# A change to a kernel

A Trainium2 kernel in raw Bass. Each change is traced through the code before it is run; then its result is given, and at the end why.

## The kernel

This version passes the check below. Parts that the changes do not touch are left out, as marked.

~~~python
from contextlib import ExitStack, contextmanager
import numpy as np
import concourse.bass as bass
from concourse import mybir
F32 = mybir.dt.float32
I32 = mybir.dt.int32
U16 = mybir.dt.uint16
BF16 = mybir.dt.bfloat16
ALU = mybir.AluOpType
ACT = mybir.ActivationFunctionType
AX = mybir.AxisListType
P = 128
D = 128
H = 4
C = D // H
ED = 4
FF = 4 * D
G = 8
GR = G * P
# ... lines 20 to 22 left out
MSG = D + H2
ROW0 = MSG + H2
DV = D + H
# ... lines 26 to 30 left out
def at_least(eng, sem, value):
    if isinstance(value, int) and value <= 0:
        return
    eng.wait_ge(sem, value)
def hold(eng, sem):
    eng.sem_inc(sem, 1)
# ... lines 37 to 49 left out
    def __init__(self, eng, sem, base=0):
        self.eng, self.sem, self.base, self.k = eng, sem, base, 0
# ... lines 52 to 59 left out
def build(nc, x, src, dst, ea, ln1g, ln1b, wq, bq, wk, bk, wv, bv, we, wskip, bskip, wbeta,
          ln2g, ln2b, w1, b1, w2, b2, wl, bl, out):
    N, E = x.shape[0], src.shape[0]
    NGN = -(-N // GR)
    NGE = -(-E // GR)
    TE, EP = NGE * G, NGE * GR
    HI = N // P + 1
# ... lines 67 to 72 stand in the diff
    def dram(name, shape, dt=F32):
        return nc.dram_tensor(name, shape, dt, kind="Internal").ap()
    dst_pad = dram("dst_pad", [EP + 2], I32)
    src_pad = dram("src_pad", [EP], I32)
    ea_pad = dram("ea_pad", [EP, ED])
    dst16 = dram("dst16", [EP], U16)
    pen_f = dram("pen_f", [EP])
    pen_b = dram("pen_b", [EP])
    through_d = dram("through_d", [TE])
# ... lines 82 to 87 stand in the diff
    dinv_d = dram("dinv_d", [HI * P])
    with ExitStack() as top:
        def sb(name, shape, dt=F32, ctx=top):
            return ctx.enter_context(nc.sbuf_tensor(name, shape, dt))
        def sem(name, ctx=top):
            return ctx.enter_context(nc.semaphore(name))
# ... lines 94 to 103 left out
        held = sem("held")
        ident = sb("ident", [P, P])
# ... lines 106 to 112 left out
        stats = sb("stats", [P, NGN, 4, G])
# ... lines 114 to 117 left out
        wsk_t = sb("wsk_t", [P, D + 1])
        w1_t = sb("w1_t", [P, FF])
# ... lines 120 to 126 left out
        b1_col = sb("b1_col", [P, 4])
        ones3 = sb("ones3", [3, P], BF16)
        b2_parts = sb("b2_parts", [3, 4 * D], BF16)
# ... lines 130 to 134 left out
        through = sb("through", [P, TE])
        node_row = sb("node_row", [P, NGN, G], I32)
        dinv = sb("dinv", [P, NGN, G])
        with phase() as (ctx, t, s):
# ... lines 139 to 188 left out
            WAYS, ZA = 4, 7
# ... lines 190 to 477 left out
        with phase() as (ctx, t, s):
            ps = lambda name: ctx.enter_context(nc.psum_tensor(name, [P, 512], F32))
            zs, zd = t("zs", [P, 2, G, D]), t("zd", [P, 2, G, D])
            at_s, at_d = t("at_s", [P, 2, G], I32), t("at_d", [P, 2, G], I32)
            z_t = t("z_t", [P, 2, 4, P])
# ... lines 483 to 487 left out
            v_sb = t("v_sb", [P, 2, G, DV])
            penf_sb, penb_sb = t("penf_sb", [G * H, 2, P]), t("penb_sb", [G * H, 2, P])
            dst_sb = t("dst_sb", [P, 2, GR], U16)
            run_max, seg_max = t("run_max", [G * H, P]), t("seg_max", [G * H, P])
            below, weight = t("below", [G * H, P]), t("weight", [G * H, P])
            msgs = t("msgs", [P, 2, G, MSG])
            same = t("same", [P, 2, G, P])
            is_lo, is_hi = t("is_lo", [P, 2, G, P], BF16), t("is_hi", [P, 2, G, HI], BF16)
            rows_sb = t("rows_sb", [P, 2, G, ROW0])
# ... lines 497 to 502 stand in the diff
            turned, z_copied, projected, valued, q_ready, scored, v_copied = (s(n) for n in ("turned", "z_copied", "projected", "valued", "q_ready", "scored", "v_copied"))
            meta_ready, ea_turned, ea_ready, alpha_ready, alpha_turned = (s(n) for n in ("meta_ready", "ea_turned", "ea_ready", "alpha_ready", "alpha_turned"))
# ... lines 505 to 510 stand in the diff
            rest, mixed3 = t("bias_rest", [3, D]), t("mixed3", [3, D])
            zeroed, wea1_done, wea1_set, wea_done, e0_step = s("zeroed"), s("wea1_done"), s("wea1_set"), s("wea_done"), s("e0_step")
            block = nc.Block()
            with block:
                @block.gpsimd
                def _(pool):
                    def index(g, slot, use):
                        for u in range(4):
                            at_least(pool, gathered[slot][u], 64 * use)
                        nc.gpsimd.tensor_copy(at_s[:, slot], src_col[:, bass.ds(g * G, G)]).then_inc(at_ready, 1)
# ... lines 521 to 538 left out
                    pipeline(pool, NGE, 2, half)
                @block.sync
                def _(sp):
# ... lines 542 to 547 stand in the diff
                            at_least(sp, scanned, 3 * (g - 1))
                            hold(sp, held)
                            for to, of in ((penf_sb, pen_f), (penb_sb, pen_b)):
                                rows = of[bass.ds(g * GR, GR)].rearrange("(t e) -> t e", t=G).unsqueeze(1).broadcast_to([G, H, P])
                                sp.dma_start(to[:, slot], rows).then_inc(pen_in[slot], 16)
                        if old:
                            g, slot, use = old
                            sp.wait_ge(sums_copied, 4 * g + 4)
# ... lines 556 to 567 stand in the diff
                        hold(pe, held)
# ... lines 569 to 578 stand in the diff
                        pe.wait_ge(ea_ready, g + 1)
                        at_least(pe, scored, 4 * g + u - 1)
                        for k in range(2):
                            q, key = (p_qk[u % 2][:, (2 * k + j) * D:(2 * k + j + 1) * D] for j in range(2))
                            t_.matmul(q, z_t[:, u % 2, 2 + k], wq_t[:], start=True, stop=True)
                            t_.matmul(key, z_t[:, u % 2, k], wkv_t[:, 0:D], start=True, stop=False)
# ... lines 585 to 590 stand in the diff
                            last = t_.matmul(val, ea_tr[:, slot], wea[:, 2 * u + k, D:D + DV], start=False, stop=True)
                        last.then_inc(valued, 1)
                    def count(g, slot, use, u):
                        pe.wait_ge(counted, 4 * g + u + 1)
                        for k in (2 * u, 2 * u + 1):
                            first = isinstance(g, int) and g == 0 and k == 0
# ... lines 597 to 605 left out
                    def half(new, old):
                        if new:
                            turn_ea(*new)
                            turn(*new, 0)
                        if old:
                            pe.wait_ge(alpha_ready, old[0] + 1)
# ... lines 612 to 617 stand in the diff
                            count(*old, 0)
                            pe.wait_ge(weighted, old[0] + 1)
                            hold(pe, held)
# ... lines 621 to 643 stand in the diff
                def _(act):
                    a = nc.scalar
# ... lines 646 to 656 stand in the diff
                    def half(new, old):
                        if new:
                            g, slot, use = new
                            act.wait_ge(ea_turned, g + 1)
                            a.activation(ea_tr[:, slot], p_ea, ACT.Copy).then_inc(ea_ready, 1)
                            copy_z(*new, 0)
                        if old:
                            g, slot, use = old
                            act.wait_ge(scanned, 3 * g + 3)
# ... lines 666 to 671 stand in the diff
                            act.wait_ge(back_turned, g + 1)
                            at_least(act, summed, 4 * (g - 1))
                            a.activation(msgs[:, slot, :, DV:MSG], p_back[:, 0:G * H].rearrange("p (t h) -> p t h", t=G), ACT.Copy).then_inc(weights_ready, 1)
                            at_least(act, stored[slot], 16 * use)
                            a.activation(rows_sb[:, slot, :, MSG:ROW0].rearrange("p t (n h) -> p t n h", n=2),
# ... lines 677 to 682 stand in the diff
                                copy_v(*new, u + 1)
                            if old:
# ... lines 685 to 690 stand in the diff
                        act.dma_start(wea1[ED:ED + 1, n * D:(n + 1) * D], bkv[0:1, n, :]).then_inc(wea1_done, 16)
# ... lines 692 to 694 left out
                    pipeline(act, NGE, 2, half)
# ... lines 696 to 781 left out
        with phase() as (ctx, t, s):
# ... lines 783 to 805 left out
            with block:
# ... lines 807 to 870 left out
                def _(dve):
# ... lines 872 to 932 left out
                    v.tensor_tensor(joined[:, :, 0:MSG], joined[:, :, 0:MSG], part[:], ALU.add).then_inc(joined_s, 1)
        with phase() as (ctx, t, s):
            ps = lambda name: ctx.enter_context(nc.psum_tensor(name, [P, 512], F32))
            WAYS = 4
# ... lines 937 to 949 stand in the diff
            norm2 = t("norm2", [P, 2, 2, G])
            norm3 = t("norm3", [P, 2, 5, G])
# ... lines 952 to 969 stand in the diff
                pipeline(eng, NGN, 6, split, WAYS)
            block = nc.Block()
            with block:
                @block.sync
                def _(sp):
                    def half(load, prep, gating, mlp, ending, last):
                        if load:
                            g, slot, use, ring, lap = load
                            at_least(sp, S["xxl_ready"], g - WAYS + 1)
# ... lines 979 to 984 stand in the diff
                                sp.wait_ge(x1_out[1 - slot], 16 * ((g - 1) // 2 + 1))
                            sp.wait_ge(S["y_ready"], 2 * g + 2)
                            hold(sp, held)
                            rows = bass.ds(first_row(g), GR)
                            sp.dma_start(x1_table[rows, :].rearrange("(p t) d -> p t d", t=G), x1_sb[:, slot]).then_inc(x1_out[slot], 16)
                        if last:
# ... lines 991 to 993 left out
                            sp.wait_ge(S["h2_ready"], g + 1)
# ... lines 995 to 1001 left out
                def _(pool):
# ... lines 1003 to 1006 left out
                    def half(load, prep, gating, mlp, ending, last):
                        if load:
                            g, slot, use, ring, lap = load
                            at_least(pool, agg_in[ring], 16 * G * lap)
                            nc.gpsimd.tensor_copy(at_n[:, ring], node_row[:, bass.ds(g, 1), :].rearrange("p a t -> p (a t)")).then_inc(S["at_ready"], 1)
                            at_least(pool, S["base_ready"], g - WAYS + 1)
                            pool.wait_ge(S["at_ready"], g + 1)
                            hold(pool, held)
                            gather(ring, range(G))
                        if gating:
# ... lines 1017 to 1022 stand in the diff
                            pool.wait_ge(S["var3"], g + 1)
                            at_least(pool, S["h2_ready"], g - 1)
                            nc.gpsimd.tensor_tensor(norm3[:, slot, 0], var3[:], half_neg[:, 0:G], ALU.pow).then_inc(S["rstd3"], 1)
                    flow(pool, half)
                @block.tensor
                def _(pe):
# ... lines 1029 to 1096 stand in the diff
                    a = nc.scalar
                    def h_of(g, slot, use, ring, lap, tiles):
                        if 0 in tiles:
# ... lines 1100 to 1106 stand in the diff
                            last.then_inc(S["h_ready"], 1)
# ... lines 1108 to 1127 stand in the diff
                            at_least(act, h2_out[slot], 16 * use)
                        for k in tiles:
                            last_ = a.activation(h2_sb[:, slot, k, 0:D], x1_sb[:, slot, k], ACT.Relu, bias=norm3[:, slot, 3, k:k + 1], scale=norm3[:, slot, 2, k:k + 1])
# ... lines 1131 to 1145 stand in the diff
                            for c in range(4):
# ... lines 1147 to 1162 stand in the diff
                def _(dve):
                    v = nc.vector
                    def evacuate(g, slot, use, ring, q):
                        if q == 0:
                            at_least(dve, x1_out[slot], 16 * use)
                            at_least(dve, S["h2_ready"], g - 1)
                        dve.wait_ge(S["f2_done"], 2 * g + q + 1)
                        dve.wait_ge(S["xxl_ready"], g + 1)
                        v.tensor_tensor(x1_sb[:, slot, 4 * q:4 * q + 4].rearrange("p a b -> p (a b)"), p_f2[q][:, :],
                                        x_xl[:, ring, 4 * q:4 * q + 4].rearrange("p a b -> p (a b)"), ALU.add).then_inc(S["y_ready"], 1)
# ... lines 1173 to 1210 stand in the diff
                            v.tensor_scalar(gate_1[:], gate_e[:], 1.0, None, ALU.add).then_inc(S["gates"], 1)
                            dve.wait_ge(S["gates"], 3 * g + 1)
                            v.reciprocal(gate[:], gate_1[:]).then_inc(S["gates"], 1)
                            dve.wait_ge(S["gates"], 3 * g + 2)
                            v.tensor_scalar(stay[:], gate[:], -1.0, 1.0, ALU.mult, ALU.add).then_inc(S["gates"], 1)
                            dve.wait_ge(S["gates"], 3 * g + 3)
                            v.tensor_tensor(keep[:], recip[:, slot], stay[:].unsqueeze(2).broadcast_to([P, G, H]), ALU.mult).then_inc(S["keep_ready"], 1)
                            dve.wait_ge(S["keep_ready"], 2 * g + 1)
                            v.tensor_tensor(base[:].rearrange("p t (h c) -> p t h c", h=H), agg[:, ring, :, 0:D].rearrange("p t (h c) -> p t h c", h=H),
                                            keep[:].unsqueeze(3).broadcast_to([P, G, H, C]), ALU.mult).then_inc(S["keep_ready"], 1)
                            dve.wait_ge(S["keep_ready"], 2 * g + 2)
# ... lines 1222 to 1231 stand in the diff
                                last_ = v.bn_stats(six2[:, k], x_l[:, slot, k])
                            last_.then_inc(S["bn2"], 1)
                            dve.wait_ge(S["bn2"], 2 * g + 1)
                            hold(dve, held)
                            for k in range(G):
                                last_ = v.bn_aggr(mv2[:, k], six2[:, k])
                            last_.then_inc(S["bn2"], 1)
# ... lines 1239 to 1241 left out
                        if ending:
                            g, slot, use, ring, lap = ending
                            dve.wait_ge(S["y_ready"], 2 * g + 2)
                            for k in range(G):
                                last_ = v.bn_stats(six3[:, k], x1_sb[:, slot, k])
                            last_.then_inc(S["bn3"], 1)
                        if gating:
                            g, slot, use, ring, lap = gating
# ... lines 1250 to 1255 stand in the diff
                            hold(dve, held)
                            for k in range(G):
                                last_ = v.bn_aggr(mv3[:, k], six3[:, k])
                            last_.then_inc(S["bn3"], 1)
                            dve.wait_ge(S["bn3"], 2 * g + 2)
                            at_least(dve, S["rstd3"], g)
                            v.tensor_scalar(var3[:], mv3[:, :, 1], EPS, None, ALU.add).then_inc(S["var3"], 1)
                        if mlp:
                            g, slot, use, ring, lap = mlp
# ... lines 1265 to 1269 left out
                            v.scalar_tensor_tensor(norm3[:, slot, 1], mv3[:, :, 0], -1.0, norm3[:, slot, 0], ALU.mult, ALU.mult).then_inc(S["norm3s"], 1)
                            v.tensor_copy(norm3[:, slot, 4], dinv[:, bass.ds(g, 1)].rearrange("p a t -> p (a t)")).then_inc(S["norm3s"], 1)
                            dve.wait_ge(S["norm3s"], 2 * g + 2)
                            v.tensor_copy(stats2[:, bass.ds(g, 1)].rearrange("p a b c -> p (a b) c"), norm3[:, slot, 0:2])
                            v.tensor_tensor(norm3[:, slot, 2:4], norm3[:, slot, 0:2], norm3[:, slot, 4].unsqueeze(1).broadcast_to([P, 2, G]), ALU.mult).then_inc(S["norm3_ready"], 1)
                    flow(dve, half)
        with phase() as (ctx, t, s):
# ... lines 1277 to 1280 left out
            rows_sb = t("rows_sb1", [P, 2, G, ROW1])
            p_sum = [ctx.enter_context(nc.psum_tensor(f"p_sum1{n}", [P, 512], F32)) for n in range(4)]
            gathered = [[s(f"e1_gathered{a}{b}") for b in range(4)] for a in range(2)]
            dst_in, stored = ([s(f"e1_{n}{a}") for a in range(2)] for n in ("dst_in", "stored"))
            at_ready, dst_ready, same_ready, summed, sums_copied = (s("e1_" + n) for n in ("at_ready", "dst_ready", "same_ready", "summed", "sums_copied"))
# ... lines 1286 to 1451 left out
                        nc.gpsimd.tensor_copy(at_n[:, slot], node_row[:, bass.ds(g, 1), :].rearrange("p a t -> p (a t)")).then_inc(S["at_ready"], 1)
# ... lines 1453 to 1512 left out
                            v.tensor_copy(norm[:, slot], stats2[:, bass.ds(g, 1)].rearrange("p a b c -> p (a b) c")).then_inc(S["tab_ready"], 1)
                            v.tensor_copy(dinv_g[:, slot], dinv[:, bass.ds(g, 1)].rearrange("p a t -> p (a t)")).then_inc(S["tab_ready"], 1)
# ... lines 1515 to 1557 left out
~~~

## The check

Each version is built for the chip and then run in the instruction-level simulator with its race detector on. The run must end, and the outputs must be finite and agree with the reference within bounds. A version can fail by a data race, a semaphore race, a deadlock, NaN or inf, wrong values, a read of memory that it has not written, or a refusal by the build. The simulator fills memory that was never written with NaN and refuses most reads of bytes that still belong to an earlier tile.

## Change 1, to the kernel above

~~~diff
--- before.py
+++ after.py
@@ -67,6 +67,7 @@
     RB = max(r for r in range(1, P + 1) if TE % r == 0)
     NB = TE // RB
     HB = -(-HI // P)
+    assert NGN == NGE
     assert N >= 3 * GR and NGE >= 4 and E % 16 == 0 and N < 65536 and TE <= 512 and HI <= 512
     def first_row(g):
         return N - GR if isinstance(g, int) and g == NGN - 1 else g * GR
@@ -82,6 +83,7 @@
     z_table = dram("z_table", [N + 1, D])
     rows0 = dram("rows0", [EP + 1, ROW0])
     rows1 = dram("rows1", [EP + 1, ROW1])
+    skip_table = dram("skip_table", [N, D + 1])
     x1_table = dram("x1_table", [N, D])
     h2_table = dram("h2_table", [N, ROW1])
     node_row_d = dram("node_row_d", [HI * P], I32)
@@ -497,6 +499,9 @@
             p_tr = [ps("p_tr0"), ps("p_tr1")]
             p_qk = [ps("p_qk0"), ps("p_qk1")]
             p_v, p_small, p_sum, p_deg = ps("p_v"), ps("p_small"), ps("p_sum"), ps("p_deg")
+            p_skip = p_v[:, 0:2 * (D + 1)]
+            zn, zn_t = t("zn", [P, 2, G, D]), t("zn_t", [P, 2, 2, P])
+            skip_sb = t("skip_sb", [P, 2, G, D + 1])
             p_alpha, p_back, p_ea = p_small[0:G * H, 0:P], p_small[:, P:P + 2 * G * H], p_small[:, 256:256 + P]
             gathered = [[s(f"gathered{a}{b}") for b in range(4)] for a in range(2)]
             dst_in, pen_in, stored = ([s(f"{n}{a}") for a in range(2)] for n in ("e0_dst_in", "e0_pen_in", "e0_stored"))
@@ -505,6 +510,8 @@
             scanned, weighted, back_turned, weights_ready = (s(n) for n in ("scanned", "weighted", "back_turned", "weights_ready"))
             same_ready, msg_ready, summed, sums_copied, prod_ready, counted = (s(n) for n in ("same_ready", "msg_ready", "summed", "sums_copied", "prod_ready", "counted"))
             at_ready, deg_done = s("at_ready"), s("deg_done")
+            zn_in, skip_out = ([s(f"e0_{n}{a}") for a in range(2)] for n in ("zn_in", "skip_out"))
+            node_turned, node_copied, node_skipped, skip_kept = (s(n) for n in ("node_turned", "node_copied", "node_skipped", "skip_kept"))
             wea1 = t("wea1", [META, D + DV])
             wea_wa = t("wea_wa", [META, D])
             part1, part2, part3 = (t(f"bias_part{n}", [3, D], BF16) for n in range(3))
@@ -542,6 +549,10 @@
                     def half(new, old):
                         if new:
                             g, slot, use = new
+                            at_least(sp, node_turned, 4 * (g - 1))
+                            hold(sp, held)
+                            rows = z_table[bass.ds(first_row(g), GR), :].rearrange("(p t) d -> p t d", t=G)
+                            sp.dma_start(zn[:, slot], rows).then_inc(zn_in[slot], 16)
                             at_least(sp, same_ready, 4 * (g - 1))
                             hold(sp, held)
                             sp.dma_start(dst_sb[:, slot], dst16[bass.ds(g * GR, GR)].unsqueeze(0).broadcast_to([P, GR])).then_inc(dst_in[slot], 16)
@@ -556,12 +567,34 @@
                             hold(sp, held)
                             rows = rows0[bass.ds(g * GR, GR), :].rearrange("(t p) c -> p t c", p=P)
                             sp.dma_start(rows, rows_sb[:, slot]).then_inc(stored[slot], 16)
+                            if isinstance(g, int) and g == NGN - 1:
+                                sp.wait_ge(skip_out[1 - slot], 16 * ((g - 1) // 2 + 1))
+                            sp.wait_ge(skip_kept, 4 * g + 4)
+                            hold(sp, held)
+                            rows = skip_table[bass.ds(first_row(g), GR), :].rearrange("(p t) d -> p t d", t=G)
+                            sp.dma_start(rows, skip_sb[:, slot]).then_inc(skip_out[slot], 16)
                     pipeline(sp, NGE, 2, half)
                     for n in range(2):
                         sp.wait_ge(stored[n], 16 * ((NGE - n + 1) // 2))
+                        sp.wait_ge(skip_out[n], 16 * ((NGE - n + 1) // 2))
                 @block.tensor
                 def _(pe):
                     t_ = nc.tensor
+                    def turn_nodes(g, slot, use, n):
+                        if n == 0:
+                            pe.wait_ge(zn_in[slot], 16 * (use + 1))
+                        at_least(pe, node_copied, 4 * g + n)
+                        hold(pe, held)
+                        for k in range(2):
+                            last = t_.transpose(p_tr[1][:, k * P:(k + 1) * P], zn[:, slot, 2 * n + k], ident[:])
+                        last.then_inc(node_turned, 1)
+                    def skips(g, slot, use, n):
+                        pe.wait_ge(node_copied, 4 * g + n + 1)
+                        pe.wait_ge(v_copied, 4 * g + n + 1)
+                        hold(pe, held)
+                        for k in range(2):
+                            last = t_.matmul(p_skip[:, k * (D + 1):(k + 1) * (D + 1)], zn_t[:, n % 2, k], wsk_t[:], start=True, stop=True)
+                        last.then_inc(node_skipped, 1)
                     def turn_ea(g, slot, use):
                         pe.wait_ge(meta_ready, 2 * g + 2)
                         at_least(pe, weights_ready, 2 * g - 2)
@@ -569,10 +602,10 @@
                         t_.transpose(p_ea, metag[:, slot].rearrange("p t j -> p (t j)"), ident[:]).then_inc(ea_turned, 1)
                     def turn(g, slot, use, u):
                         pe.wait_ge(gathered[slot][u], 64 * (use + 1))
-                        at_least(pe, z_copied, 4 * g + u - 1)
+                        at_least(pe, z_copied, 4 * g + u)
                         for j, z in enumerate((zs, zd)):
                             for k in range(2):
-                                last = t_.transpose(p_tr[u % 2][:, (2 * j + k) * P:(2 * j + k + 1) * P], z[:, slot, 2 * u + k], ident[:])
+                                last = t_.transpose(p_tr[0][:, (2 * j + k) * P:(2 * j + k + 1) * P], z[:, slot, 2 * u + k], ident[:])
                         last.then_inc(turned, 1)
                     def project(g, slot, use, u):
                         pe.wait_ge(z_copied, 4 * g + u + 1)
@@ -585,6 +618,7 @@
                             last = t_.matmul(key, ea_tr[:, slot], wea[:, 2 * u + k, 0:D], start=False, stop=True)
                         last.then_inc(projected, 1)
                         at_least(pe, v_copied, 4 * g + u)
+                        at_least(pe, skip_kept, 4 * g + u)
                         for k in range(2):
                             val = p_v[:, k * DV:(k + 1) * DV]
                             t_.matmul(val, z_t[:, u % 2, k], wkv_t[:, D:D + DV], start=True, stop=False)
@@ -612,6 +646,7 @@
                             pe.wait_ge(ea_ready, old[0] + (2 if new else 1))
                             t_.transpose(p_alpha, alpha[:, old[1]].rearrange("p t h -> p (t h)"), ident[:]).then_inc(alpha_turned, 1)
                         if new:
+                            turn_nodes(*new, 0)
                             turn(*new, 1)
                             project(*new, 0)
                         if old:
@@ -621,23 +656,31 @@
                             t_.transpose(p_back[:, 0:G * H], weight[:], ident[0:G * H, 0:G * H])
                             t_.transpose(p_back[:, G * H:2 * G * H], seg_max[:], ident[0:G * H, 0:G * H]).then_inc(back_turned, 1)
                         if new:
+                            skips(*new, 0)
+                            turn_nodes(*new, 1)
                             turn(*new, 2)
                             project(*new, 1)
                         if old:
                             count(*old, 1)
                             add_up(*old, 0)
                         if new:
+                            skips(*new, 1)
+                            turn_nodes(*new, 2)
                             turn(*new, 3)
                             project(*new, 2)
                         if old:
                             count(*old, 2)
                             add_up(*old, 1)
                         if new:
+                            skips(*new, 2)
+                            turn_nodes(*new, 3)
                             project(*new, 3)
                         if old:
                             count(*old, 3)
                             add_up(*old, 2)
                             add_up(*old, 3)
+                        if new:
+                            skips(*new, 3)
                     pe.wait_ge(wea_done, 16 * G)
                     pipeline(pe, NGE, 2, half)
                 @block.scalar
@@ -646,11 +689,20 @@
                     def copy_z(g, slot, use, u):
                         act.wait_ge(turned, 4 * g + u + 1)
                         at_least(act, valued, 4 * g + u - 1)
-                        a.activation(z_t[:, u % 2].rearrange("p a b -> p (a b)"), p_tr[u % 2][:, :], ACT.Copy).then_inc(z_copied, 1)
+                        a.activation(z_t[:, u % 2].rearrange("p a b -> p (a b)"), p_tr[0][:, :], ACT.Copy).then_inc(z_copied, 1)
                     def copy_v(g, slot, use, u):
                         act.wait_ge(valued, 4 * g + u + 1)
                         at_least(act, msg_ready, 4 * g + u - 7)
                         a.activation(v_sb[:, slot, 2 * u:2 * u + 2], p_v[:, 0:2 * DV].rearrange("p (t c) -> p t c", t=2), ACT.Copy).then_inc(v_copied, 1)
+                    def copy_nodes(g, slot, use, n):
+                        act.wait_ge(node_turned, 4 * g + n + 1)
+                        at_least(act, node_skipped, 4 * g + n - 1)
+                        a.activation(zn_t[:, n % 2].rearrange("p a b -> p (a b)"), p_tr[1][:, 0:2 * P], ACT.Copy, bias=1.0).then_inc(node_copied, 1)
+                    def keep_skip(g, slot, use, n):
+                        act.wait_ge(node_skipped, 4 * g + n + 1)
+                        if n == 0:
+                            at_least(act, skip_out[slot], 16 * use)
+                        a.activation(skip_sb[:, slot, 2 * n:2 * n + 2], p_skip.rearrange("p (t c) -> p t c", t=2), ACT.Copy).then_inc(skip_kept, 1)
                     def copy_sums(g, slot, use, u):
                         act.wait_ge(summed, 4 * g + u + 1)
                         a.activation(rows_sb[:, slot, 2 * u:2 * u + 2, 0:MSG], p_sum[:, 0:2 * MSG].rearrange("p (t c) -> p t c", t=2), ACT.Copy).then_inc(sums_copied, 1)
@@ -666,6 +718,7 @@
                             at_least(act, back_turned, g)
                             a.activation(weight[:], below[:], ACT.Exp, scale=SCALE).then_inc(weighted, 1)
                         if new:
+                            copy_nodes(*new, 0)
                             copy_z(*new, 1)
                             copy_v(*new, 0)
                         if old:
@@ -677,6 +730,9 @@
                                          p_back[:, G * H:2 * G * H].rearrange("p (t h) -> p t h", t=G).unsqueeze(2).broadcast_to([P, G, 2, H]),
                                          ACT.Copy).then_inc(weights_ready, 1)
                         for u in (0, 1, 2):
+                            if new:
+                                keep_skip(*new, u)
+                                copy_nodes(*new, u + 1)
                             if new and u < 2:
                                 copy_z(*new, u + 2)
                             if new:
@@ -685,6 +741,8 @@
                                 copy_sums(*old, u)
                         if old:
                             copy_sums(*old, 3)
+                        if new:
+                            keep_skip(*new, 3)
                     act.wait_ge(zeroed, 2)
                     for n in range(2):
                         act.dma_start(wea1[0:ED, n * D:(n + 1) * D], we_sb[:]).then_inc(wea1_done, 16)
@@ -937,13 +995,13 @@
             x_sb = t("xb", [P, WAYS, G, D])
             agg = t("agg", [P, WAYS, G, ROW0])
             at_n = t("at_n", [P, WAYS, G], I32)
-            norm = t("normb", [P, WAYS, 4, G])
-            h_sb, z_sb = t("hb", [P, WAYS, G, D]), t("zb", [P, G, D])
-            z_t = t("ztb", [P, 2, 4, P])
+            norm = t("normb", [P, WAYS, 2, G])
+            h_sb, skip_sb = t("hb", [P, WAYS, G, D]), t("skipb", [P, WAYS, G, D + 1])
             den, recip = t("den", [P, G, H]), t("recip", [P, 2, G, H])
-            wa_prod, wa_sum = t("wa_prod", [P, G, H]), t("wa_sum", [P, 2, G])
+            wa_prod, wa_sum = t("wa_prod", [P, G, H]), t("wa_sum", [P, G])
             keep, base = t("keep", [P, G, H]), t("base", [P, G, D])
-            logit, gate_e, gate_1, gate, stay = (t(n, [P, G]) for n in ("logit", "gate_e", "gate_1", "gate", "stay"))
+            logit = t("logit", [P, 2, G])
+            gate_e, gate_1, gate, stay = (t(n, [P, G]) for n in ("gate_e", "gate_1", "gate", "stay"))
             x_l, x_xl = t("x_l", [P, 2, G, D]), t("x_xl", [P, WAYS, G, D])
             six2, mv2, var2 = t("six2", [P, G, 6]), t("mv2", [P, G, 2]), t("var2", [P, G])
             six3, mv3, var3 = t("six3", [P, G, 6]), t("mv3", [P, G, 2]), t("var3", [P, G])
@@ -952,18 +1010,15 @@
             z2, z2_t = t("z2", [P, G, D]), t("z2_t", [P, 2, 4, P])
             act1 = t("act1", [P, 2, 4, 4 * P])
             x1_sb, h2_sb = t("x1b", [P, 2, G, D]), t("h2b", [P, 2, G, ROW1])
-            p_t = ps("p_t")
-            p_skip = [ps(f"p_skip{n}") for n in range(3)]
-            p_f1 = [ps("p_f10"), ps("p_f11")]
+            p_t = [ps("p_t0"), ps("p_t1")]
+            p_f1 = [ps(f"p_f1{n}") for n in range(4)]
             p_f2 = [ps("p_f20"), ps("p_f21")]
             S = {n: s("b_" + n) for n in (
-                "at_ready tab_ready h_ready z_ready zt_turned zt_copied skipped logit_ready recips wa_ready "
+                "at_ready tab_ready h_ready logit_ready recips wa_ready "
                 "gate_exp gates keep_ready base_ready xl_ready bn2 var2 rstd2 norm2_ready "
-                "z2_ready z2_turned z2_copied f1_done f1_copied f2_done y_ready xxl_ready bn3 var3 rstd3 norm3s norm3_ready h2_ready").split()}
-            x_in, agg_in = ([s(f"b_{n}{a}") for a in range(WAYS)] for n in ("x_in", "agg_in"))
+                "z2_ready z2_more z2_turned z2_copied f1_done f1_copied f2_done y_ready xxl_ready bn3 var3 rstd3 norm3s norm3_ready h2_ready").split()}
+            x_in, skip_in, agg_in = ([s(f"b_{n}{a}") for a in range(WAYS)] for n in ("x_in", "skip_in", "agg_in"))
             x1_out, h2_out = ([s(f"b_{n}{a}") for a in range(2)] for n in ("x1_out", "h2_out"))
-            def skip_of(k):
-                return p_skip[k // 3][:, k % 3 * (D + 1):(k % 3 + 1) * (D + 1)]
             def flow(eng, half):
                 def split(*groups):
                     half(*[(v[0], v[1] % 2, 2 * v[2] + v[1] // 2, v[1], v[2]) if v else None for v in groups])
@@ -979,6 +1034,8 @@
                             hold(sp, held)
                             rows = x[bass.ds(first_row(g), GR), :].rearrange("(p t) d -> p t d", t=G)
                             sp.dma_start(x_sb[:, ring], rows).then_inc(x_in[ring], 16)
+                            rows = skip_table[bass.ds(first_row(g), GR), :].rearrange("(p t) d -> p t d", t=G)
+                            sp.dma_start(skip_sb[:, ring], rows).then_inc(skip_in[ring], 16)
                         if ending:
                             g, slot, use, *_ = ending
                             if isinstance(g, int) and g == NGN - 1:
@@ -1017,6 +1074,7 @@
                             g, slot, use, *_ = gating
                             pool.wait_ge(S["var2"], g + 1)
                             at_least(pool, S["z2_ready"], 2 * (g - 1))
+                            at_least(pool, S["z2_more"], g - 1)
                             nc.gpsimd.tensor_tensor(norm2[:, slot, 0], var2[:], half_neg[:, 0:G], ALU.pow).then_inc(S["rstd2"], 1)
                         if ending:
                             g, slot, use, *_ = ending
@@ -1029,68 +1087,35 @@
                     t_ = nc.tensor
                     def turn_z2(g, slot, q):
                         pe.wait_ge(S["z2_ready"], 2 * g + q + 1)
-                        at_least(pe, S["z2_copied"], 2 * g + q)
-                        if q == 0:
-                            at_least(pe, S["zt_copied"], min(2 * g + 4, 2 * NGN) if isinstance(g, int) else 2 * g + 4)
-                        hold(pe, held)
+                        if q == 1:
+                            pe.wait_ge(S["z2_more"], g + 1)
+                        at_least(pe, S["z2_copied"], 2 * (g - 1) + q + 1)
                         for k in range(4):
-                            last = t_.transpose(p_t[:, k * P:(k + 1) * P], z2[:, 4 * q + k], ident[:])
+                            last = t_.transpose(p_t[q][:, k * P:(k + 1) * P], z2[:, 4 * q + k], ident[:])
                         last.then_inc(S["z2_turned"], 1)
-                    def turn_z(g, slot, q):
-                        pe.wait_ge(S["z_ready"], 2 * g + q + 1)
-                        at_least(pe, S["zt_copied"], 2 * g + q)
-                        if q == 0:
-                            at_least(pe, S["z2_copied"], 2 * g - 2)
-                        hold(pe, held)
-                        for k in range(4):
-                            last = t_.transpose(p_t[:, k * P:(k + 1) * P], z_sb[:, 4 * q + k], ident[:])
-                        last.then_inc(S["zt_turned"], 1)
-                    def skips(g, q):
-                        pe.wait_ge(S["zt_copied"], 2 * g + q + 1)
-                        if q == 0:
-                            at_least(pe, S["xl_ready"], g)
-                        hold(pe, held)
-                        for k in range(4 * q, 4 * q + 4):
-                            last = t_.matmul(skip_of(k), z_t[:, q, k % 4], wsk_t[:], start=True, stop=True)
-                        last.then_inc(S["skipped"], 1)
                     def up(g, q):
                         pe.wait_ge(S["z2_copied"], 2 * g + q + 1)
                         for c in range(4):
-                            at_least(pe, S["f1_copied"], 8 * g + 4 * q + c - 1)
-                            t_.matmul(p_f1[c % 2][:, :], w1_t[:, c * P:(c + 1) * P], z2_t[:, q].rearrange("p a b -> p (a b)"),
+                            at_least(pe, S["f1_copied"], 8 * g + 4 * q + c - 3)
+                            t_.matmul(p_f1[c][:, :], w1_t[:, c * P:(c + 1) * P], z2_t[:, q].rearrange("p a b -> p (a b)"),
                                       start=True, stop=True).then_inc(S["f1_done"], 1)
-                    def down(g, q, tiles):
-                        if 0 in tiles:
-                            at_least(pe, S["y_ready"], 2 * (g - 1) + q + 1)
-                            pe.wait_ge(S["f1_copied"], 8 * g + 4 * q + 4)
-                            hold(pe, held)
-                            t_.matmul(p_f2[q][:, :], ones3[:], b2_parts[:], start=True, stop=False)
-                        for k in tiles:
+                    def down(g, q):
+                        at_least(pe, S["y_ready"], 2 * (g - 1) + q + 1)
+                        pe.wait_ge(S["f1_copied"], 8 * g + 4 * q + 4)
+                        hold(pe, held)
+                        t_.matmul(p_f2[q][:, :], ones3[:], b2_parts[:], start=True, stop=False)
+                        for k in range(4):
                             for c in range(4):
                                 last = t_.matmul(p_f2[q][:, k * D:(k + 1) * D], act1[:, q, c, k * P:(k + 1) * P], w2_t[:, c], start=False, stop=(k == 3 and c == 3))
-                        if 3 in tiles:
-                            last.then_inc(S["f2_done"], 1)
+                        last.then_inc(S["f2_done"], 1)
                     def half(load, prep, gating, mlp, ending, last):
                         if mlp:
-                            turn_z2(mlp[0], mlp[1], 0)
-                        if gating:
-                            skips(gating[0], 0)
-                        if mlp:
-                            turn_z2(mlp[0], mlp[1], 1)
-                        if gating:
-                            skips(gating[0], 1)
-                        if mlp:
-                            up(mlp[0], 0)
-                            up(mlp[0], 1)
-                            down(mlp[0], 0, range(4))
-                        if prep:
-                            turn_z(prep[0], prep[1], 0)
-                        if mlp:
-                            down(mlp[0], 1, range(2))
-                        if prep:
-                            turn_z(prep[0], prep[1], 1)
-                        if mlp:
-                            down(mlp[0], 1, range(2, 4))
+                            for q in range(2):
+                                turn_z2(mlp[0], mlp[1], q)
+                            for q in range(2):
+                                up(mlp[0], q)
+                            for q in range(2):
+                                down(mlp[0], q)
                     flow(pe, half)
                 @block.scalar
                 def _(act):
@@ -1100,7 +1125,6 @@
                             act.wait_ge(x_in[ring], 16 * (lap + 1))
                             act.wait_ge(S["tab_ready"], g + 1)
                             at_least(act, S["base_ready"], g - WAYS + 1)
-                            at_least(act, S["z_ready"], 2 * (g - WAYS + 1))
                         for k in tiles:
                             last = a.activation(h_sb[:, ring, k], x_sb[:, ring, k], ACT.Relu, bias=norm[:, ring, 1, k:k + 1], scale=norm[:, ring, 0, k:k + 1])
                         if G - 1 in tiles:
@@ -1108,20 +1132,16 @@
                     def z2_of(g, slot, ring, q):
                         act.wait_ge(S["norm2_ready"], g + 1)
                         at_least(act, S["z2_turned"], 2 * (g - 1) + q + 1)
-                        for k in range(4 * q, 4 * q + 4):
+                        for k in range(4 * q, 4 * q + 4 - q):
                             last = a.activation(z2[:, k], x_l[:, slot, k], ACT.Identity, bias=norm2[:, slot, 1, k:k + 1], scale=norm2[:, slot, 0, k:k + 1])
                         last.then_inc(S["z2_ready"], 1)
                     def copy_z2(g, q):
                         act.wait_ge(S["z2_turned"], 2 * g + q + 1)
                         at_least(act, S["f1_done"], 8 * (g - 1) + 4 * q + 4)
-                        a.activation(z2_t[:, q].rearrange("p a b -> p (a b)"), p_t[:, :], ACT.Copy).then_inc(S["z2_copied"], 1)
-                    def copy_z(g, q):
-                        act.wait_ge(S["zt_turned"], 2 * g + q + 1)
-                        at_least(act, S["skipped"], 2 * (g - 1) + q + 1)
-                        a.activation(z_t[:, q].rearrange("p a b -> p (a b)"), p_t[:, :], ACT.Copy, bias=1.0).then_inc(S["zt_copied"], 1)
+                        a.activation(z2_t[:, q].rearrange("p a b -> p (a b)"), p_t[q][:, :], ACT.Copy).then_inc(S["z2_copied"], 1)
                     def relu(g, q, c):
                         act.wait_ge(S["f1_done"], 8 * g + 4 * q + c + 1)
-                        a.activation(act1[:, q, c], p_f1[c % 2][:, :], ACT.Relu, bias=b1_col[:, c:c + 1]).then_inc(S["f1_copied"], 1)
+                        a.activation(act1[:, q, c], p_f1[c][:, :], ACT.Relu, bias=b1_col[:, c:c + 1]).then_inc(S["f1_copied"], 1)
                     def h2_of(g, slot, use, tiles):
                         if 0 in tiles:
                             act.wait_ge(S["norm3_ready"], g + 1)
@@ -1131,15 +1151,14 @@
                         if G - 1 in tiles:
                             a.activation(h2_sb[:, slot, :, D], norm3[:, slot, 4], ACT.Copy).then_inc(S["h2_ready"], 1)
                     def half(load, prep, gating, mlp, ending, last):
+                        if gating:
+                            act.wait_ge(S["logit_ready"], gating[0] + 1)
+                            a.activation(gate_e[:], logit[:, gating[1]], ACT.Exp, scale=-1.0).then_inc(S["gate_exp"], 1)
                         if mlp:
                             copy_z2(mlp[0], 0)
+                            copy_z2(mlp[0], 1)
                         if last:
-                            h2_of(last[0], last[1], last[2], range(4))
-                        if mlp:
-                            copy_z2(mlp[0], 1)
-                        if gating:
-                            act.wait_ge(S["logit_ready"], 3 * gating[0] + 3)
-                            a.activation(gate_e[:], logit[:], ACT.Exp, scale=-1.0).then_inc(S["gate_exp"], 1)
+                            h2_of(last[0], last[1], last[2], range(2))
                         for q in range(2):
                             if mlp:
                                 at_least(act, S["f2_done"], 2 * (mlp[0] - 1) + q + 1)
@@ -1147,16 +1166,13 @@
                                 if mlp:
                                     relu(mlp[0], q, c)
                                 if last and c % 2 == 1:
-                                    h2_of(last[0], last[1], last[2], (4 + 2 * q + c // 2,))
+                                    h2_of(last[0], last[1], last[2], (2 + 2 * q + c // 2,))
+                        if last:
+                            h2_of(last[0], last[1], last[2], range(6, G))
                         if load:
                             h_of(*load, range(G))
-                        if prep:
-                            copy_z(prep[0], 0)
                         if gating:
                             z2_of(gating[0], gating[1], gating[3], 0)
-                        if prep:
-                            copy_z(prep[0], 1)
-                        if gating:
                             z2_of(gating[0], gating[1], gating[3], 1)
                     flow(act, half)
                 @block.vector
@@ -1173,38 +1189,11 @@
                     def half(load, prep, gating, mlp, ending, last):
                         if load:
                             g, slot, use, ring, lap = load
-                            at_least(dve, S["z_ready"], 2 * (g - WAYS + 1))
-                            v.tensor_copy(norm[:, ring], stats[:, bass.ds(g, 1)].rearrange("p a b c -> p (a b) c")).then_inc(S["tab_ready"], 1)
+                            at_least(dve, S["h_ready"], g - WAYS + 1)
+                            v.tensor_copy(norm[:, ring], stats[:, bass.ds(g, 1), 0:2].rearrange("p a b c -> p (a b) c")).then_inc(S["tab_ready"], 1)
                         if ending:
                             g, slot, use, ring, lap = ending
                             evacuate(g, slot, use, ring, 1)
-                        if prep:
-                            g, slot, use, ring, lap = prep
-                            dve.wait_ge(S["tab_ready"], g + 1)
-                            dve.wait_ge(S["h_ready"], g + 1)
-                            for q in range(2):
-                                at_least(dve, S["zt_turned"], 2 * (g - 1) + q + 1)
-                                for k in range(4 * q, 4 * q + 4):
-                                    last_ = v.tensor_scalar(z_sb[:, k], h_sb[:, ring, k], norm[:, ring, 2, k:k + 1], norm[:, ring, 3, k:k + 1], ALU.mult, ALU.add)
-                                last_.then_inc(S["z_ready"], 1)
-                        if gating:
-                            g, slot, use, ring, lap = gating
-                            dve.wait_ge(S["wa_ready"], 2 * g + 2)
-                            for n in range(3):
-                                tiles = slice(3 * n, min(3 * n + 3, G))
-                                dve.wait_ge(S["skipped"], 2 * g + (1 if n == 0 else 2))
-                                both = p_skip[n][:, 0:3 * (D + 1)].rearrange("p (t c) -> p t c", t=3)[:, 0:tiles.stop - tiles.start]
-                                v.tensor_tensor(logit[:, tiles], both[:, :, D], wa_sum[:, slot, tiles], ALU.add).then_inc(S["logit_ready"], 1)
-                        if prep:
-                            g, slot, use, ring, lap = prep
-                            dve.wait_ge(agg_in[ring], 16 * G * (lap + 1))
-                            v.tensor_scalar(den[:], agg[:, ring, :, DV:MSG], 1e-16, None, ALU.add).then_inc(S["recips"], 1)
-                            dve.wait_ge(S["recips"], 2 * g + 1)
-                            v.reciprocal(recip[:, slot], den[:]).then_inc(S["recips"], 1)
-                            dve.wait_ge(S["recips"], 2 * g + 2)
-                            v.tensor_tensor(wa_prod[:], agg[:, ring, :, D:DV], recip[:, slot], ALU.mult).then_inc(S["wa_ready"], 1)
-                            dve.wait_ge(S["wa_ready"], 2 * g + 1)
-                            v.tensor_reduce(wa_sum[:, slot], wa_prod[:], AX.X, ALU.add).then_inc(S["wa_ready"], 1)
                         if gating:
                             g, slot, use, ring, lap = gating
                             dve.wait_ge(S["gate_exp"], g + 1)
@@ -1222,10 +1211,10 @@
                             dve.wait_ge(S["h_ready"], g + 1)
                             v.tensor_tensor(base[:], base[:], h_sb[:, ring], ALU.add).then_inc(S["base_ready"], 1)
                             dve.wait_ge(S["base_ready"], g + 1)
-                            dve.wait_ge(S["logit_ready"], 3 * g + 3)
                             at_least(dve, S["z2_ready"], 2 * (g - 1))
+                            at_least(dve, S["z2_more"], g - 1)
                             for k in range(G):
-                                last_ = v.scalar_tensor_tensor(x_l[:, slot, k], skip_of(k)[:, 0:D], gate[:, k:k + 1], base[:, k], ALU.mult, ALU.add)
+                                last_ = v.scalar_tensor_tensor(x_l[:, slot, k], skip_sb[:, ring, k, 0:D], gate[:, k:k + 1], base[:, k], ALU.mult, ALU.add)
                             last_.then_inc(S["xl_ready"], 1)
                             dve.wait_ge(S["xl_ready"], g + 1)
                             for k in range(G):
@@ -1250,6 +1239,23 @@
                             dve.wait_ge(S["rstd2"], g + 1)
                             v.scalar_tensor_tensor(norm2[:, slot, 1], mv2[:, :, 0], -1.0, norm2[:, slot, 0], ALU.mult, ALU.mult).then_inc(S["norm2_ready"], 1)
                             v.tensor_tensor(x_xl[:, ring], x_l[:, slot], x_sb[:, ring], ALU.add).then_inc(S["xxl_ready"], 1)
+                            dve.wait_ge(S["norm2_ready"], g + 1)
+                            at_least(dve, S["z2_turned"], 2 * g)
+                            v.tensor_scalar(z2[:, G - 1], x_l[:, slot, G - 1], norm2[:, slot, 0, G - 1:G], norm2[:, slot, 1, G - 1:G], ALU.mult, ALU.add).then_inc(S["z2_more"], 1)
+                        if prep:
+                            g, slot, use, ring, lap = prep
+                            dve.wait_ge(agg_in[ring], 16 * G * (lap + 1))
+                            v.tensor_scalar(den[:], agg[:, ring, :, DV:MSG], 1e-16, None, ALU.add).then_inc(S["recips"], 1)
+                            dve.wait_ge(S["recips"], 2 * g + 1)
+                            v.reciprocal(recip[:, slot], den[:]).then_inc(S["recips"], 1)
+                            dve.wait_ge(S["recips"], 2 * g + 2)
+                            v.tensor_tensor(wa_prod[:], agg[:, ring, :, D:DV], recip[:, slot], ALU.mult).then_inc(S["wa_ready"], 1)
+                            dve.wait_ge(S["wa_ready"], 2 * g + 1)
+                            v.tensor_reduce(wa_sum[:], wa_prod[:], AX.X, ALU.add).then_inc(S["wa_ready"], 1)
+                            dve.wait_ge(S["wa_ready"], 2 * g + 2)
+                            dve.wait_ge(skip_in[ring], 16 * (lap + 1))
+                            at_least(dve, S["gate_exp"], g - 1)
+                            v.tensor_tensor(logit[:, slot], skip_sb[:, ring, :, D], wa_sum[:], ALU.add).then_inc(S["logit_ready"], 1)
                         if ending:
                             g, slot, use, ring, lap = ending
                             dve.wait_ge(S["bn3"], 2 * g + 1)
~~~

### Trace

1. The diff, hunk by hunk.
 - Setup: `assert NGN == NGE`; new DRAM `skip_table [N, D+1]`.
 - Edge phase storage: `p_skip` aliases columns 0:258 of `p_v`; new `zn`, `zn_t`, `skip_sb`; semaphores `zn_in`, `skip_out`, `node_turned`, `node_copied`, `node_skipped`, `skip_kept`.
 - Edge sync: a load of `z_table` rows, a store of `skip_sb`, tail waits.
 - Edge tensor: `turn_nodes` in `p_tr[1]`, `skips` in `p_v`; `turn` moves wholly to `p_tr[0]`.
 - Edge scalar: `copy_nodes`, `keep_skip`.
 - Node phase: `z_sb`, `z_t`, `p_skip` banks and their stages go; `skip_sb` ring of 4, `p_t` of 2 banks, `p_f1` of 4; logit moves into `prep`; z2 tile 7 moves to the vector engine under `z2_more`.

2. Space. Edge PSUM: 2+2+4 = 8 banks, unchanged. Node PSUM: 2+4+2 = 8. The edge phase gains 8192+2048+8256 bytes per partition. The node phase gains 16512 and loses 4096 (`zb`), 4096 (`ztb`) and small items. The printed large node buffers come to about 135 KiB against some 208 KiB usable. No space fault shows.

3. The assert. The values of N and E are not printed. It is needed because node groups now ride the edge loop; nothing printed contradicts it, and its outcome cannot be settled here.

4. `p_tr[0]`, now single. `turn(g,u)` waits `z_copied >= 4g+u`, which is the copy of the preceding turn. At g=0: u=0 needs nothing, u=1 needs 1. `copy_z` keeps `valued >= 4g+u-1`, so `z_t[:, u%2]` is rewritten only after project u-2. Closed.

5. `p_tr[1]` and `zn_t`. `turn_nodes(g,n)` waits `node_copied >= 4g+n`; `copy_nodes` waits `node_turned >= 4g+n+1` and `node_skipped >= 4g+n-1`, so half n%2 is free after skips n-2. For g=2, n=1 these are 9, 10 and 8. The bank is never written by tensor while scalar reads it, so the collision the Trainium skill's PSUM page warns of has no opening.

6. Can `p_v` be overwritten too early by its two uses? `skips(u)` waits `v_copied >= 4g+u+1`; the next value matmul waits `skip_kept >= 4g+u`. At g=1, u=0 that is 4, meaning `keep_skip(0,3)` at the end of group 0. Each skip matmul is a complete start/stop group, so clearing bits across the bank loses no open sum; the value groups run one after another. Both directions are ordered by these waits.

7. Does the edge order deadlock? Tensor, middle trip: turn 0, alpha, turn_nodes 0, turn 1, project 0, back, skips 0, turn_nodes 1, turn 2, project 1 (needs `skip_kept` 4g+1). Scalar: copy_z 0, weight, copy_nodes 0, copy_z 1, copy_v 0, weights, keep_skip 0, copy_nodes 1, copy_z 2, copy_v 1, copy_sums 0. Every scalar item before keep_skip 0 needs only tensor work issued before project 1. `copy_sums(old,0)` needs add_up 0, which precedes skips 1 and project 2; project 2 needs keep_skip 1, which follows copy_sums 0. Project 3 likewise needs keep_skip 2, behind copy_sums 1, whose add_up precedes it. At the end, skips 3 needs copy_v 3 and copy_nodes 3, both in the u=2 pass; add_up 2 and 3 come before it. No cycle. First trip (no old) and last (no new) drop terms only.

8. `zn` reload waits `node_turned >= 4(g-1)`: groups through g-2 read, which frees that slot. Sync stores group g-1 in trip g after `skip_kept >= 4(g-1)+4`, reached in trip g-1. `keep_skip(g,0)` waits `skip_out[slot] >= 16*use`, the store of g-2, issued in trip g-1. One DMA per semaphore is in flight.

9. Last group overlap. `first_row(NGN-1) = N-GR` overlaps group NGN-2 in `skip_table`; the store waits `skip_out[1 - slot]` to 16*((g-1)//2+1), covering that group. Tail waits cover both slots: for NGE=5, 48 and 32. Readers in the later phase see complete rows.

10. Values. The old path formed z from h with norm rows 2 and 3, transposed it, and added 1.0 in the copy; the new one transposes `z_table` rows and adds the same 1.0. The lines that fill `z_table` and `wsk_t` are left out; `wsk_t` lives in the outer scope, and nothing printed says it is filled late. The (p t) row layout matches between store and load.

11. Node ring buffers. `skip_sb[ring]` is overwritten after the x load's wait `xxl_ready >= g-3`; vector has by then waited `xl_ready` and `gate_exp` for group g-4, so both its reads are complete. `norm` now waits `h_ready >= g-3`, its only reader being `h_of`. `h_sb` keeps `base_ready`, its last reader.

12. Does the moved logit race? `logit[:, slot]` waits `gate_exp >= g-1`, so g-2 was consumed. The exponent of group g rewrites `gate_e`: `logit(g)` follows `gating(g-1)` on vector, where `gates >= 3(g-1)+1` proved the `gate_e` read finished. `wa_sum`, now single, is rewritten after vector waited `gate_exp` for the preceding group, which implies its logit completed.

13. z2. Scalar writes tiles 0-3, then `range(4, 7)`; vector writes tile 7 after `norm2_ready >= g+1` and `z2_turned >= 2g`. `turn_z2` q=1 waits `z2_ready` 2g+2 and `z2_more` g+1. Rewrites of `x_l` and `norm2` wait both `z2_ready` 2(g-1) and `z2_more` g-1. A tensor_scalar with two fp32 pointer scalars meets the shared-dtype rule.

14. MLP. `p_t[q]` waits `z2_copied >= 2(g-1)+q+1`. `p_f1[c]` waits `f1_copied >= 8g+4q+c-3`, exactly the copy four matmuls back. `act1[:, q]` waits `f2_done`. `h2_of` covers 0-1, 2-5, 6-7 once each. Waiting `z2_turned` 2g in gating needs tensor's turn of the current mlp group, fed from the previous trip, so no loop closes.

15. The slice `stats[:, bass.ds(g, 1), 0:2]` merged as "(a b)" has a of size 1; whether the builder merges strides there is unseen. The shape [P, 2, G] fits.

16. Weighing: no printed race, cycle or unwritten read survives. The riskiest new access is the second use of `p_v`, closed by `at_least(pe, skip_kept, 4 * g + u)` with the `v_copied` wait in `skips`. Remaining risk lies in the unprinted shapes and setup lines. The forecast is a pass.

Verdict before the run: it passes the check (chance of passing: 83 in 100).

### Result

The version passed the check. It also gave the right result on a Trainium2 chip.

## Why change 1 passed

A near version failed with a data race:

~~~text
PsumBankConflict: PSUM bank conflict (core 0): Activation READ(p_vt) and the earlier PE WRITE(p_vt) both use PSUM bank 4, partitions 0-31, and nothing orders them: the earlier instruction is PE instruction #66 and engine Activation is only synchronized with PE instructions through #64.
Prior Instruction I-2370 :  PE Matmult out=[dt.float32@p_vt_set+264:[[512, 128], [1, 128]]] in=[dt.float32@ident_set:[[128, 128], [1, 128]], dt.float32@zn_set+128:[[2048, 128], [1, 128]]] start_tensor_calc=True stop_tensor_calc=True is_transpose=True tile_size=(128, 128) tile_position=(0, 0)  update:S[node_turned]++1
[cut]
~~~

From that version to this one (the hunks that bear on the fault; 2 others are left out):

~~~diff
--- before.py
+++ after.py
@@ -499,11 +499,9 @@
             p_tr = [ps("p_tr0"), ps("p_tr1")]
             p_qk = [ps("p_qk0"), ps("p_qk1")]
-            p_vt, p_small, p_node, p_deg = ps("p_vt"), ps("p_small"), ps("p_node"), ps("p_deg")
-            p_v, p_turn = p_vt[:, 0:2 * DV], [p_node[:, 0:P], p_vt[:, 2 * DV:2 * DV + P]]
-            p_skip = p_node[:, P:P + 2 * (D + 1)]
-            p_alpha, p_ea, p_back = p_small[0:G * H, 0:P], p_small[:, 0:P], p_small[:, P:P + 2 * G * H]
-            p_sum = p_small[:, P + 2 * G * H:P + 2 * G * H + 2 * MSG]
+            p_v, p_small, p_sum, p_deg = ps("p_v"), ps("p_small"), ps("p_sum"), ps("p_deg")
+            p_skip = p_v[:, 0:2 * (D + 1)]
             zn, zn_t = t("zn", [P, 2, G, D]), t("zn_t", [P, 2, 2, P])
             skip_sb = t("skip_sb", [P, 2, G, D + 1])
+            p_alpha, p_back, p_ea = p_small[0:G * H, 0:P], p_small[:, P:P + 2 * G * H], p_small[:, 256:256 + P]
             gathered = [[s(f"gathered{a}{b}") for b in range(4)] for a in range(2)]
             dst_in, pen_in, stored = ([s(f"{n}{a}") for a in range(2)] for n in ("e0_dst_in", "e0_pen_in", "e0_stored"))
@@ -589,9 +587,9 @@
                         hold(pe, held)
                         for k in range(2):
-                            last = t_.transpose(p_turn[k], zn[:, slot, 2 * n + k], ident[:])
+                            last = t_.transpose(p_tr[1][:, k * P:(k + 1) * P], zn[:, slot, 2 * n + k], ident[:])
                         last.then_inc(node_turned, 1)
                     def skips(g, slot, use, n):
                         pe.wait_ge(node_copied, 4 * g + n + 1)
-                        at_least(pe, skip_kept, 4 * g + n)
+                        pe.wait_ge(v_copied, 4 * g + n + 1)
                         hold(pe, held)
                         for k in range(2):
@@ -600,13 +598,13 @@
                     def turn_ea(g, slot, use):
                         pe.wait_ge(meta_ready, 2 * g + 2)
-                        at_least(pe, scanned, 3 * g - 3)
+                        at_least(pe, weights_ready, 2 * g - 2)
                         hold(pe, held)
                         t_.transpose(p_ea, metag[:, slot].rearrange("p t j -> p (t j)"), ident[:]).then_inc(ea_turned, 1)
                     def turn(g, slot, use, u):
                         pe.wait_ge(gathered[slot][u], 64 * (use + 1))
-                        at_least(pe, z_copied, 4 * g + u - 1)
+                        at_least(pe, z_copied, 4 * g + u)
                         for j, z in enumerate((zs, zd)):
                             for k in range(2):
-                                last = t_.transpose(p_tr[u % 2][:, (2 * j + k) * P:(2 * j + k + 1) * P], z[:, slot, 2 * u + k], ident[:])
+                                last = t_.transpose(p_tr[0][:, (2 * j + k) * P:(2 * j + k + 1) * P], z[:, slot, 2 * u + k], ident[:])
                         last.then_inc(turned, 1)
                     def project(g, slot, use, u):
@@ -621,4 +619,5 @@
                         last.then_inc(projected, 1)
                         at_least(pe, v_copied, 4 * g + u)
+                        at_least(pe, skip_kept, 4 * g + u)
                         for k in range(2):
                             val = p_v[:, k * DV:(k + 1) * DV]
@@ -646,37 +645,35 @@
                             pe.wait_ge(alpha_ready, old[0] + 1)
                             pe.wait_ge(ea_ready, old[0] + (2 if new else 1))
-                            hold(pe, held)
                             t_.transpose(p_alpha, alpha[:, old[1]].rearrange("p t h -> p (t h)"), ident[:]).then_inc(alpha_turned, 1)
                         if new:
+                            turn_nodes(*new, 0)
                             turn(*new, 1)
                             project(*new, 0)
-                            turn_nodes(*new, 0)
                         if old:
                             count(*old, 0)
                             pe.wait_ge(weighted, old[0] + 1)
-                            at_least(pe, weights_ready, 2 * old[0])
                             hold(pe, held)
                             t_.transpose(p_back[:, 0:G * H], weight[:], ident[0:G * H, 0:G * H])
                             t_.transpose(p_back[:, G * H:2 * G * H], seg_max[:], ident[0:G * H, 0:G * H]).then_inc(back_turned, 1)
                         if new:
+                            skips(*new, 0)
+                            turn_nodes(*new, 1)
                             turn(*new, 2)
                             project(*new, 1)
-                            skips(*new, 0)
-                            turn_nodes(*new, 1)
                         if old:
                             count(*old, 1)
                             add_up(*old, 0)
                         if new:
+                            skips(*new, 1)
+                            turn_nodes(*new, 2)
                             turn(*new, 3)
                             project(*new, 2)
-                            skips(*new, 1)
-                            turn_nodes(*new, 2)
                         if old:
                             count(*old, 2)
                             add_up(*old, 1)
                         if new:
-                            project(*new, 3)
                             skips(*new, 2)
                             turn_nodes(*new, 3)
+                            project(*new, 3)
                         if old:
                             count(*old, 3)
@@ -693,15 +690,13 @@
                         act.wait_ge(turned, 4 * g + u + 1)
                         at_least(act, valued, 4 * g + u - 1)
-                        a.activation(z_t[:, u % 2].rearrange("p a b -> p (a b)"), p_tr[u % 2][:, :], ACT.Copy).then_inc(z_copied, 1)
+                        a.activation(z_t[:, u % 2].rearrange("p a b -> p (a b)"), p_tr[0][:, :], ACT.Copy).then_inc(z_copied, 1)
                     def copy_v(g, slot, use, u):
                         act.wait_ge(valued, 4 * g + u + 1)
                         at_least(act, msg_ready, 4 * g + u - 7)
-                        a.activation(v_sb[:, slot, 2 * u:2 * u + 2], p_v.rearrange("p (t c) -> p t c", t=2), ACT.Copy).then_inc(v_copied, 1)
+                        a.activation(v_sb[:, slot, 2 * u:2 * u + 2], p_v[:, 0:2 * DV].rearrange("p (t c) -> p t c", t=2), ACT.Copy).then_inc(v_copied, 1)
                     def copy_nodes(g, slot, use, n):
                         act.wait_ge(node_turned, 4 * g + n + 1)
                         at_least(act, node_skipped, 4 * g + n - 1)
-                        for k in range(2):
-                            last = a.activation(zn_t[:, n % 2, k], p_turn[k], ACT.Copy, bias=1.0)
-                        last.then_inc(node_copied, 1)
+                        a.activation(zn_t[:, n % 2].rearrange("p a b -> p (a b)"), p_tr[1][:, 0:2 * P], ACT.Copy, bias=1.0).then_inc(node_copied, 1)
                     def keep_skip(g, slot, use, n):
                         act.wait_ge(node_skipped, 4 * g + n + 1)
@@ -724,7 +719,7 @@
                             a.activation(weight[:], below[:], ACT.Exp, scale=SCALE).then_inc(weighted, 1)
                         if new:
+                            copy_nodes(*new, 0)
                             copy_z(*new, 1)
                             copy_v(*new, 0)
-                            copy_nodes(*new, 0)
                         if old:
                             act.wait_ge(back_turned, g + 1)
~~~

The easiest place to break is the sharing of PSUM banks between the new node work and the value projection. The deciding rule is on the PSUM skill page, and the message enforces it: two engines must not touch one bank and quadrant unordered, even at disjoint columns.

The near version placed `p_turn[1]` at `p_vt[:, 2 * DV:2 * DV + P]`, which starts at column 264, beside `p_v` in columns 0 to 263. Tensor ran `project(*new, 0)` and then `turn_nodes(*new, 0)`, whose printed waits were `zn_in` and `node_copied`, not `v_copied`. The message shows that transpose (`p_vt_set+264`, input `zn_set+128`, so n=0, k=1) as PE #66, while Activation was synchronized only through #64. The reader is likely `copy_v`, which waits `valued` and reads `p_v`; the message does not name it.

Here the transposes go to `p_tr[1]`, which only they use because `turn` now stays in `p_tr[0]`. `at_least(pe, node_copied, 4 * g + n)` holds each rewrite until scalar's copy is done. The bank of `p_v` is now shared with `p_skip`, but ordered both ways: `pe.wait_ge(v_copied, 4 * g + n + 1)` in `skips`, and `at_least(pe, skip_kept, 4 * g + u)` before the next value matmul. This version with either wait taken out was not run.

The trace in hindsight. The deciding steps are 5 and 6: they put the node transposes alone in `p_tr[1]` and closed both directions of the shared `p_v` bank. At g=1, u=0 the value matmul needs `skip_kept` 4, which is correct. The pass settles the doubts of step 3 on the assert and step 15 on the merged slice, and the left-out filling of `z_table` and `wsk_t` in step 10, for the inputs tested. The chip run also gave the right result.

To carry over. When new matmul or transpose outputs are placed in a PSUM bank that another engine is reading, check for a wait on that reader before the write, even when the columns are disjoint, and check the return direction too.
